# A change to a kernel

A Trainium2 kernel in raw Bass. Each change is traced through the code before it is run; then its result is given, and at the end why.

## The inputs

The reference program's inputs, by name, type and shape:

~~~text
L0_attn_x: float32 [2, 1024, 128]
L0_attn_ln_l_g: float32 [128]
L0_attn_ln_l_b: float32 [128]
L0_attn_ln_g_g: float32 [128]
L0_attn_ln_g_b: float32 [128]
L0_attn_wl_in: float32 [384, 128]
L0_attn_bl_in: float32 [384]
L0_attn_wl_out: float32 [128, 128]
L0_attn_bl_out: float32 [128]
L0_attn_wg_in: float32 [384, 128]
L0_attn_bg_in: float32 [384]
L0_attn_wg_out: float32 [128, 128]
L0_attn_bg_out: float32 [128]
L0_ffn_index_b: int32 [256]
L0_ffn_index_t: int32 [256]
L0_ffn_sw1: float32 [64, 128]
L0_ffn_sb1: float32 [64]
L0_ffn_sw2: float32 [64, 128]
L0_ffn_sb2: float32 [64]
L0_ffn_sw3: float32 [128, 64]
L0_ffn_sb3: float32 [128]
L0_ffn_s_ln_g: float32 [64]
L0_ffn_s_ln_b: float32 [64]
L0_ffn_sg_w: float32 [1, 128]
L0_ffn_sg_b: float32 [1]
L0_ffn_eg_w: float32 [8, 128]
L0_ffn_eg_b: float32 [8]
L0_ffn_exp_bias: float32 [8]
L0_ffn_ew1: float32 [8, 64, 128]
L0_ffn_eb1: float32 [8, 64]
L0_ffn_ew2: float32 [8, 64, 128]
L0_ffn_eb2: float32 [8, 64]
L0_ffn_ew3: float32 [8, 128, 64]
L0_ffn_eb3: float32 [8, 128]
L0_ffn_sel_ln_g: float32 [64]
L0_ffn_sel_ln_b: float32 [64]
L1_attn_w_q: float32 [16, 64, 128]
L1_attn_w_k: float32 [16, 64, 128]
L1_attn_w_v: float32 [16, 64, 128]
L1_attn_w_o: float32 [128, 1024]
L1_ffn_gate_w: float32 [128, 8]
L1_ffn_w1: float32 [8, 128, 512]
L1_ffn_b1: float32 [8, 512]
L1_ffn_w2: float32 [8, 512, 128]
L1_ffn_b2: float32 [8, 128]
L2_attn_ln_w: float32 [2, 128]
L2_attn_ln_b: float32 [2, 128]
L2_attn_Wk: float32 [2, 128, 128]
L2_attn_Wv: float32 [2, 128, 128]
L2_attn_Wr: float32 [2, 128, 128]
L2_attn_Wo: float32 [2, 128, 128]
L2_ffn_wg1: float32 [128, 32]
L2_ffn_bg1: float32 [32]
L2_ffn_wg2: float32 [32, 8]
L2_ffn_w_in: float32 [8, 128, 256]
L2_ffn_w_out: float32 [8, 256, 128]
L3_attn_Wq: float32 [16, 128, 8]
L3_attn_Wk: float32 [16, 128, 8]
L3_attn_Wv: float32 [16, 128, 8]
L3_attn_gn_weight: float32 [128]
L3_attn_gn_bias: float32 [128]
L3_attn_Wout: float32 [128, 128]
L3_ffn_Wg: float32 [128, 8]
L3_ffn_W1: float32 [8, 128, 256]
L3_ffn_b1: float32 [8, 256]
L3_ffn_W2: float32 [8, 256, 128]
L3_ffn_b2: float32 [8, 128]
~~~

## The kernel

This version passes the check below. Parts that the changes do not touch are left out, as marked.

~~~python
from contextlib import ExitStack
import concourse.bass as bass
from concourse import mybir
F32 = mybir.dt.float32
I32 = mybir.dt.int32
BF16 = mybir.dt.bfloat16
ALU = mybir.AluOpType
ACT = mybir.ActivationFunctionType
AX = mybir.AxisListType
P = 128
D = 128
B = 2
T = 1024
NT = B * T // P
TB = T // P
GT = 4
NG = NT // GT
GW = GT * P
NE = 8
EPS = 1e-5
class Steps:
    def __init__(self, eng, sem):
        self.eng, self.sem, self.base, self.k, self.turn, self.per = eng, sem, 0, 0, None, 0
    def done(self, ins):
        ins.then_inc(self.sem, 1)
        self.k += 1
        at = self.base + self.k
        self.eng.wait_ge(self.sem, at if self.turn is None else self.turn * self.per + at)
    def loop(self, turn, per, first=0):
# ... lines 30 to 33 left out
class Core:
    def __init__(self, nc, ctx):
        self.nc, self.ctx, self.shared = nc, ctx, {}
        self.x = self.sb("x", [P, NT, D])
        self.xn = self.sb("xn", [P, NT, D])
        self.xnT = self.sb("xnT", [P, NT * P])
        self.acc = self.sb("acc", [P, NT, D])
        self.ident = self.sb("ident", [P, P])
        self.stat = self.sb("stat", [P, NT, 6])
        self.small = self.sb("small", [P, 24, NT])
# ... lines 44 to 50 stand in the diff
        self.arena = self.sb("arena", [P, 19840])
        h, glowT, route = carve(self.arena, (2, GW), (NT * P,), (6, NT * NE))
        self.moe_h, self.glowT = h, glowT[0:32, :]
# ... lines 54 to 57 left out
    def sb(self, name, shape, dt=F32):
        return self.ctx.enter_context(self.nc.sbuf_tensor(name, shape, dt))
# ... lines 60 to 62 left out
        sem, start = self.shared[name]
# ... lines 64 to 67 left out
    def sem(self, name):
        return self.ctx.enter_context(self.nc.semaphore(name))
def carve(area, *shapes):
    at, out = 0, []
    for shape in shapes:
        n = 1
        for s in shape:
            n *= s
        v = area[:, at:at + n]
        if len(shape) == 2:
            v = v.rearrange("p (a b) -> p a b", b=shape[1])
        elif len(shape) == 3:
            v = v.rearrange("p (a b c) -> p a b c", b=shape[1], c=shape[2])
        out.append(v)
        at += n
    assert at <= area.shape[1], at
    return out
# ... lines 85 to 87 left out
    for _ in range(3):
# ... lines 89 to 91 left out
def token_stats(dve, k, g):
    stat, x = k.stat.rearrange("p t c -> p (t c)"), k.x.rearrange("p t d -> p (t d)")
    for j in range(GT):
        ins = dve.bn_stats(stat[:, bass.ds(g * (GT * 6) + j * 6, 6)], x[:, bass.ds(g * GW + j * D, D)])
    k.stats_given = True
    return ins
def row_stats(dve, st, src, stat, n, width, sm, inner=False, given=False):
# ... lines 99 to 102 left out
    mean, rstd, d, v, t, v2, r2 = (sm[:, k, 0:n] for k in range(7))
# ... lines 104 to 113 left out
    rsqrt(dve, st, v2, rstd, t)
    if inner:
        st.done(dve.tensor_tensor(d, rstd, rstd, ALU.mult))
# ... lines 117 to 119 left out
        st.done(dve.tensor_tensor(rstd, rstd, r2, ALU.mult))
    return mean, rstd
class Signal:
    def __init__(self, sem, start):
        self.sem, self.start = sem, start
    def at(self, n):
        return self.start + n
class Norm:
    def __init__(self, k, n):
# ... lines 129 to 142 stand in the diff
        st.done(ins)
def norm_tensor(pe, k, s):
    for g in range(NG):
        pe.wait_ge(s.rows.sem, s.rows.at(g + 1))
        if g >= 2:
            pe.wait_ge(s.ready.sem, s.ready.at(g - 1))
        for j in range(GT):
            ins = pe.transpose(k.ps[:, 6 + g % 2, j * P:(j + 1) * P], k.xn[:, g * GT + j, :], k.ident[:, :])
        ins.then_inc(s.turned.sem, 1)
def norm_scalar(act, k, s, scale=None, bias=None):
    for g in range(NG):
        act.wait_ge(s.turned.sem, s.turned.at(g + 1))
        dst, src = k.xnT[:, g * GW:(g + 1) * GW], k.ps[:, 6 + g % 2, :]
        if scale is None:
            ins = act.activation(dst, src, ACT.Copy)
        else:
            ins = act.activation(dst, src, ACT.Identity, bias=bias, scale=scale)
# ... lines 160 to 162 left out
        self.norm = Norm(k, n)
        self.nf, self.func, self.w, self.gate = nf, func, w, gate
# ... lines 165 to 171 left out
        self.hidden = k.counted("moe_hidden", NG * NE * nf)
        self.y_mm = k.counted("moe_y_mm", NG * NE * nf)
        self.y_used = k.counted("moe_y_used", NG * NE)
def moe_tensor(pe, k, s):
# ... lines 176 to 178 left out
    if s.gate == "gelu":
        for g in range(NG):
            pe.wait_ge(s.norm.ready.sem, s.norm.ready.at(g + 1))
# ... lines 182 to 184 left out
    pe.wait_ge(s.norm.ready.sem, s.norm.ready.at(NG))
# ... lines 186 to 188 left out
        ins = pe.matmul(k.ps[:, 4, t * NE:(t + 1) * NE], lhs, rhs, start=True, stop=True)
    ins.then_inc(s.logits.sem, 1)
    nf, S = s.nf, NE * s.nf
    with pe.Fori(0, NG) as g:
        def hidden(i):
            pe.wait_ge(s.hidden.sem, s.hidden.at(g * S + i + 1))
            e, f = divmod(i, nf)
            pe.matmul(k.ps[:, i % 2, :], w.w1[:, e, f * P:(f + 1) * P], k.xnT[:, bass.ts(g, GW)],
                      start=True, stop=True).then_inc(s.hidden_mm.sem, 1)
        hidden(0)
        for i in range(S):
# ... lines 200 to 202 left out
            pe.wait_ge(s.hidden.sem, s.hidden.at(g * S + i + 3))
# ... lines 204 to 210 left out
def moe_scalar(act, k, s):
    w = s.w
    act.wait_ge(w.loaded, w.loads)
    if s.hidden.start == 0:
        act.sem_inc(s.hidden.sem, 2)
# ... lines 216 to 223 left out
    S = NE * s.nf
    with act.Fori(0, NG) as g:
        for i in range(S):
# ... lines 227 to 229 left out
            act.activation(w.h[:, i % 2, :], k.ps[:, i % 2, :], s.func, **kw).then_inc(s.hidden.sem, 1)
def moe_vector(dve, st, k, s):
# ... lines 232 to 237 left out
    R = k.route
    lg = k.ps[:, 4, 0:NT * NE].rearrange("p (t e) -> p t e", e=NE)
    m1, m2, i1, tot = (k.small[:, 8 + q, :] for q in range(4))
    def wide(v):
        return v.unsqueeze(2).broadcast_to([P, NT, NE])
# ... lines 243 to 250 left out
    dve.tensor_tensor(R[:, 4], R[:, 0], wide(m1), ALU.subtract).then_inc(s.gap.sem, 1)
# ... lines 252 to 258 left out
    dve.tensor_tensor(k.comb[:, :, :], R[:, 2], wide(tot), ALU.mult).then_inc(s.routed.sem, 1)
# ... lines 260 to 262 left out
    S = NE * s.nf
    with dve.Fori(0, NG) as g:
        st.loop(g, NE * (w.b2 is not None) + 2)
        for e in range(NE):
            dve.wait_ge(s.y_used.sem, s.y_used.at(g * NE + e + 2))
            if w.b2 is not None:
                for j in range(GT):
                    acc, gate = k.acc[:, bass.ds(g * GT + j, 1), :], k.comb[:, bass.ds(g * GT + j, 1), e]
# ... lines 271 to 287 left out
class Causal:
    HEADS, DH = 16, 64
# ... lines 290 to 295 left out
        self.norm, self.w = Norm(k, n), w
# ... lines 297 to 323 left out
def causal_pool(pool, k, s):
    w = s.w
    pool.wait_ge(w.loaded, w.loads)
    pool.wait_ge(s.norm.rows.sem, s.norm.rows.at(1))
# ... lines 328 to 336 left out
def causal_tensor(pe, k, s):
    w, U = s.w, s.U
    norm_tensor(pe, k, s.norm)
    pe.wait_ge(s.norm.ready.sem, s.norm.ready.at(NG))
    def project(what, g, pair, b, bank):
        at = b * T + g * GW
# ... lines 343 to 350 left out
    def scores(f, b, u):
# ... lines 352 to 357 left out
        for i, qt, _, width in s.spans(u):
            for c in range(0, width, GW):
                n = min(GW, width - c)
                for h in range(2):
                    rows = slice(64 * h, 64 * h + 64)
# ... lines 363 to 372 left out
        for i, (_, kt, m, at) in enumerate(s.quads(u)):
# ... lines 374 to 381 left out
    def values(f, b, qts, first=False):
# ... lines 383 to 398 left out
    def output(n, pair):
        pe.wait_ge(s.o_out, n + 1)
        pe.wait_ge(s.wo_slice, pair + 1)
        for j in range(GT):
            for h in range(2):
                rows = slice(64 * h, 64 * h + 64)
# ... lines 405 to 408 left out
    def pair(p, first=False, last=False):
# ... lines 410 to 460 left out
    pair(0, first=True)
# ... lines 462 to 466 left out
def causal_scalar(act, k, s):
# ... lines 468 to 473 left out
    def exp(f, b, u, first=False):
        for h in range(2):
# ... lines 476 to 478 left out
            src = k.ps[:, 2 * h:2 * h + 2, :].rearrange("p a b -> p (a b)")
# ... lines 480 to 484 left out
        for i, (qt, a, m, _) in enumerate(s.quads(u)):
# ... lines 486 to 495 left out
    def pair(p, first=False, last=False):
# ... lines 497 to 517 left out
    pair(0, first=True)
# ... lines 519 to 522 left out
def causal_vector(dve, st, k, s):
    U = s.U
    norm_vector(dve, st, k, s.norm)
    def kv_copy(what, f, b, g, bank):
# ... lines 527 to 529 left out
        else:
            tiles = b * TB + g * GT
            ins = dve.tensor_copy(s.v[:, tiles:tiles + GT, :], k.ps[:, bank, :].rearrange("p (j d) -> p j d", d=P))
        ins.then_inc(s.kv_out, 1)
    def negmax(f, u):
        for h in range(2):
            dve.wait_ge(s.scores, 2 * (f * U + u) + (h + 1))
            src = k.ps[:, 2 * h:2 * h + 2, :].rearrange("p a b -> p (a b)")
# ... lines 538 to 541 left out
        for i, (qt, a, m, _) in enumerate(s.quads(u)):
# ... lines 543 to 557 left out
    def pair(p, first=False, last=False):
# ... lines 559 to 577 left out
    pair(0, first=True)
# ... lines 579 to 587 left out
        ins = token_stats(dve, k, g)
# ... lines 589 to 592 left out
        self.norm = Norm(k, n)
# ... lines 594 to 641 left out
    norm_vector(dve, st, k, None, dst=s.h)
    st.done(dve.memset(s.decay[:, :], s.DECAY))
    for i in range(s.LAYERS):
        norm_vector(dve, st, k, s.norms[i], src=s.h)
# ... lines 646 to 668 left out
class Retention:
    DH = 8
    CHUNKS = NT // B
    def __init__(self, k, n, w):
        self.norm, self.w = Norm(k, n), w
# ... lines 674 to 693 left out
        (self.qm, self.kT, self.qd, self.v, self.kd, self.oT, self.vm, self.S, self.KV, self.gr, self.gs) = carve(
            k.arena, (4, NT * P), (NT * P,), (NT * P,), (NT, P), (NT, P), (NT * P,), (2, 544), (P,), (P,),
            (NG * 6,), (10, B))
# ... lines 697 to 701 left out
def retention_pool(pool, k, s):
    pool.wait_ge(s.norm.ready.sem, s.norm.ready.at(NG))
    pool.memset(s.vm[:, :, :], 0.0).then_inc(s.cleared, 1)
def retention_tensor(pe, k, s):
# ... lines 706 to 708 left out
    for g in range(NG):
        bank, cols = 4 * (g % 2), slice(g * GW, (g + 1) * GW)
        pe.wait_ge(s.norm.ready.sem, s.norm.ready.at(NG if g >= 1 else 1))
# ... lines 712 to 719 left out
        for at, rhs in ((bank + 2, w.wk), (bank + 3, w.wv)):
# ... lines 721 to 725 left out
    def scores(n):
        pe.wait_ge(s.masked, 4 * (n // GT + 1))
        for half in range(2):
# ... lines 729 to 733 left out
            for j in range(2):
                rows = slice(64 * half + 32 * j, 64 * half + 32 * j + 32)
                pe.matmul(k.ps[:, 2 * (i % 3) + j, :], s.kT[rows, n * P:(n + 1) * P],
                          s.qm[rows, :, n * P:(n + 1) * P], start=True, stop=True,
                          tile_position=(rows.start, 0)).then_inc(s.scores, 1)
# ... lines 739 to 772 left out
def retention_scalar(act, k, s):
# ... lines 774 to 776 left out
    for g in range(NG):
        act.wait_ge(s.qd_out, g + 1)
        for m in range(4):
            act.activation(s.qm[:, m, g * GW:(g + 1) * GW], s.qd[:, g * GW:(g + 1) * GW], ACT.Copy,
                           scale=w.rows[:, m:m + 1]).then_inc(s.masked, 1)
    def spread(n):
# ... lines 783 to 786 left out
        dst = s.vm[:, n % 2, :].rearrange("p (m x) -> p m x", x=P + 8)[:, :, 0:P]
# ... lines 788 to 796 left out
def retention_vector(dve, st, k, s):
# ... lines 798 to 800 left out
    def tiles(v):
        return v.rearrange("p (j d) -> p j d", d=P)
    def every(v, n):
        return v[:, :].unsqueeze(1).broadcast_to([P, n, P])
    for g in range(NG):
# ... lines 806 to 816 left out
        dve.tensor_copy(s.v[:, g * GT:(g + 1) * GT, :], tiles(k.ps[:, bank + 3, :])).then_inc(s.kv_out, 1)
# ... lines 818 to 842 left out
    G = s.gs
    parts = s.gr.rearrange("p (b g o c) -> p b (g o) c", b=B, o=2, c=3)
    mean, var, dm = G[:, 0, :], G[:, 1, :], G[:, 2, :]
    d4 = s.KV[:, 0:4 * B].rearrange("p (b c) -> p b c", c=4)
    st.done(dve.tensor_reduce(dm, parts[:, :, :, 1], AX.X, ALU.add))
    dve.tensor_scalar(mean, dm, 0.25, None, ALU.mult).then_inc(s.sums, 1)
# ... lines 849 to 866 left out
    for b in range(B):
        o = s.oT[:, b * T:(b + 1) * T]
        dve.tensor_scalar(o, o, G[:, 8, b:b + 1], G[:, 9, b:b + 1], ALU.mult, ALU.add).then_inc(s.normed, 1)
    for g in range(NG):
        dve.wait_ge(s.y_mm, g + 1)
        x = k.x[:, g * GT:(g + 1) * GT, :]
        dve.tensor_tensor(x, k.ps[:, g, :].rearrange("p (j d) -> p j d", d=D), x, ALU.add)\
            .then_inc(s.y_used, 1)
        dve.wait_ge(s.y_used, g + 1)
        ins = token_stats(dve, k, g)
    st.done(ins)
class L0Moe:
    H, M = 64, 256
    MT = M // P
    def __init__(self, k, n, w):
        self.norm, self.w = Norm(k, n), w
        self.onehot = k.counted("l0_onehot", NT + 4)
        self.u_mm = k.counted("l0_u_mm", NG)
        self.u_out = k.counted("l0_u_out", NG)
        self.gathered = k.counted("l0_gathered", 1)
# ... lines 887 to 895 left out
        self.sig = k.counted("l0_sig", 3)
        self.pre = k.counted("l0_pre", 1)
        self.e_mm = k.counted("l0_e_mm", 1)
        self.e_out = k.counted("l0_e_out", 1)
        self.scattered = k.counted("l0_scattered", 2)
# ... lines 901 to 909 stand in the diff
    for q in range(NE // 2):
        ins = pe.matmul(k.ps[0:NE, 1, 0:D], w.bsel[:, q, :], w.ew3[:, q, :], start=(q == 0), stop=(q == NE // 2 - 1))
    ins.then_inc(w.prep_mm, 1)
def prepare_vector(dve, st, k, w):
    dve.wait_ge(w.loaded, w.loads)
    st.done(dve.memset(w.sb_rows[:, :], 1.0))
    st.done(dve.tensor_scalar(w.sb_rows[:, :], w.sb_rows[:, :], w.ln[:, 1:2], None, ALU.mult))
    st.done(dve.tensor_scalar(w.bsel[:, :, :], w.bmask[:, :, :], w.ln[:, 3:4], None, ALU.mult))
# ... lines 918 to 935 stand in the diff
    for m in range(s.MT):
        pool.iota(s.hotT[:, m, :], pattern=[[1, NT * P]], base=0, channel_multiplier=0,
                  allow_small_or_imprecise_dtypes=True).then_inc(s.onehot.sem, 1)
        pool.wait_ge(s.onehot.sem, s.onehot.at(NT + 2 * m + 1))
        pool.tensor_scalar(s.hotT[:, m, :], s.hotT[:, m, :], w.numberc[:, m:m + 1], None, ALU.is_equal)\
            .then_inc(s.onehot.sem, 1)
def l0moe_tensor(pe, k, s):
    w = s.w
    norm_tensor(pe, k, s.norm)
    if s.first:
        prepare_tensor(pe, k, w)
        pe.wait_ge(w.prep, 2)
    for g in range(NG):
        pe.wait_ge(s.norm.ready.sem, s.norm.ready.at(g + 1))
        for j in range(GT):
            t = g * GT + j
            ins = pe.matmul(k.ps[:, g, j * P:(j + 1) * P], k.xnT[:, t * P:(t + 1) * P], w.sw12[:, :],
                            start=True, stop=True)
        ins.then_inc(s.u_mm.sem, 1)
    pe.wait_ge(s.norm.rows.sem, s.norm.rows.at(NG))
    for t in range(NT):
        pe.wait_ge(s.onehot.sem, s.onehot.at(t + 1))
        ins = pe.matmul(k.ps[:, 4, 0:s.M], k.xn[:, t, :], s.hot[:, t, :], start=(t == 0), stop=(t == NT - 1))
# ... lines 959 to 966 left out
        ins = pe.matmul(k.ps[:, 5, m * 9:m * 9 + 9], s.xmT[:, m * P:(m + 1) * P], w.score[:, :],
                        start=True, stop=True)
    ins.then_inc(s.m_mm.sem, 1)
    def turn(src, n):
        for q in range(2):
            for j in range(4):
                i = 4 * q + j
                ins = pe.transpose(k.ps[:, 6 + q, j * P:(j + 1) * P],
                                   src[:, 2 * i:2 * i + 2, :].rearrange("p a b -> p (a b)"), k.ident[:, :])
            ins.then_inc(s.zT_ps.sem, 1)
    pe.wait_ge(s.z.sem, s.z.at(1))
    pe.wait_ge(s.norm.ready.sem, s.norm.ready.at(NG))
    turn(s.z_sb, 0)
    pe.wait_ge(s.zT.sem, s.zT.at(2))
    pe.wait_ge(s.m_out.sem, s.m_out.at(1))
    for q in range(2):
        for t in range(8 * q, 8 * q + 8):
            j = t % 8 // 2
            rows = slice(64 * (t % 2), 64 * (t % 2) + 64)
            ins = pe.matmul(k.ps[:, 2 * (t % 2) + q, j * P:(j + 1) * P], s.zTs[rows, (t // 2) * P:(t // 2 + 1) * P],
                            w.sw3g[rows, :], start=True, stop=True)
        ins.then_inc(s.s_mm.sem, 1)
# ... lines 989 to 995 stand in the diff
    for m in range(s.MT):
        for q in range(NE // 2):
            pe.matmul(k.ps[:, 5, m * P:(m + 1) * P], s.zTs[:, (4 * m + q) * P:(4 * m + q + 1) * P],
                      w.ew3g[:, q, :], start=(q == 0), stop=False)
        ins = pe.matmul(k.ps[:, 5, m * P:(m + 1) * P], s.cT[0:NE, m * P:(m + 1) * P], w.B3[:, :],
# ... lines 1001 to 1004 left out
    pe.wait_ge(s.onehot.sem, s.onehot.at(NT + 2 * s.MT))
    for t in range(NT):
        for m in range(s.MT):
            ins = pe.matmul(k.ps[:, t // 2, 256 * (t % 2):256 * (t % 2) + P + 2],
                            s.hotT[:, m, t * P:(t + 1) * P], s.scat[:, m, :],
                            start=(m == 0), stop=(m == s.MT - 1))
        if t % (NT // 2) == NT // 2 - 1:
            ins.then_inc(s.scattered.sem, 1)
def l0moe_scalar(act, k, s):
    norm_scalar(act, k, s.norm)
    act.wait_ge(s.u_out.sem, s.u_out.at(NG))
    act.activation(s.s[:, :, :], s.u[:, :, 0:s.H], ACT.Silu).then_inc(s.silu.sem, 1)
    act.wait_ge(s.gathered.sem, s.gathered.at(1))
    act.activation(s.xmT, k.ps[:, 4, 0:s.M], ACT.Copy).then_inc(s.xm.sem, 1)
    act.wait_ge(s.m_out.sem, s.m_out.at(1))
    act.activation(s.rt[:, 1, :], s.rt[:, 0, :], ACT.Sigmoid).then_inc(s.sig.sem, 1)
    act.wait_ge(s.z.sem, s.z.at(1))
    act.activation(s.s[:, :, :], s.um[:, :, 0:s.H], ACT.Silu).then_inc(s.silu.sem, 1)
# ... lines 1023 to 1026 left out
    act.activation(s.mix[:, 2, :], s.mix[:, 1, :], ACT.Exp).then_inc(s.sig.sem, 1)
    act.activation(s.mix[:, 3, :], s.mix[:, 1, :], ACT.Exp, scale=-1.0).then_inc(s.sig.sem, 1)
    act.wait_ge(s.s_mm.sem, s.s_mm.at(2))
    for q in range(2):
        act.wait_ge(s.zT_ps.sem, s.zT_ps.at(q + 3))
        act.activation(s.zTs[:, q * 512:(q + 1) * 512], k.ps[:, 6 + q, :], ACT.Copy).then_inc(s.zT.sem, 1)
    act.wait_ge(s.zT_ps.sem, s.zT_ps.at(5))
# ... lines 1034 to 1056 stand in the diff
        dve.tensor_tensor(s.um[:, 8 * m:8 * m + 8, :].rearrange("p a b -> p (a b)"),
                          k.ps[:, 2 * m:2 * m + 2, :].rearrange("p a b -> p (a b)"), w.eb12[:, :], ALU.add)
    dve.tensor_tensor(s.rt[:, 0, :].rearrange("p (m e) -> p m e", e=9),
                      k.ps[:, 5, 0:18].rearrange("p (m e) -> p m e", e=9),
                      w.score_b[:, :].unsqueeze(1).broadcast_to([P, s.MT, 9]), ALU.add).then_inc(s.m_out.sem, 1)
    MT, R = s.MT, s.rt
    dve.wait_ge(s.sig.sem, s.sig.at(1))
    def by_e(row, lo=0, n=NE):
        return R[:, row, :].rearrange("p (m e) -> p m e", e=9)[:, :, lo:lo + n]
    def wide(v, n=NE):
        return v.unsqueeze(2).broadcast_to([P, MT, n])
    best, diff, ea, eb, w0, w1 = (s.mix[:, i, :] for i in range(6))
    st.done(dve.tensor_tensor(by_e(2), by_e(1, 1), w.exp_b[:, :].unsqueeze(1).broadcast_to([P, MT, NE]), ALU.add))
    st.done(dve.tensor_reduce(best, by_e(2), AX.X, ALU.max))
    st.done(dve.tensor_tensor(by_e(3), by_e(2), wide(best), ALU.is_equal))
    st.done(dve.scalar_tensor_tensor(by_e(3), by_e(3), -float(NE), k.iota8[:, 0:MT, :], ALU.mult, ALU.add))
    st.done(dve.tensor_reduce(best, by_e(3), AX.X, ALU.min))
    st.done(dve.tensor_tensor(by_e(4), by_e(3), wide(best), ALU.is_equal))
    st.done(dve.tensor_tensor(by_e(5), by_e(4), by_e(1, 1), ALU.mult))
# ... lines 1076 to 1092 stand in the diff
            dve.tensor_tensor(s.so[:, 8 * q + odd:8 * q + 8:2, :],
                              k.ps[:, 2 * odd + q, :].rearrange("p (j d) -> p j d", d=P),
                              w.b3[:, :].unsqueeze(1).broadcast_to([P, GT, P]), ALU.add).then_inc(s.s_out.sem, 1)
    dve.tensor_scalar(s.scat[:, :, P], w0, -1.0, None, ALU.add)
    dve.memset(s.scat[:, :, P + 1], 1.0)
    dve.wait_ge(s.e_mm.sem, s.e_mm.at(1))
    dve.tensor_copy(s.scat[:, :, 0:P], k.ps[:, 5, 0:s.M].rearrange("p (m d) -> p m d", d=P)).then_inc(s.e_out.sem, 1)
    cols = k.ps[:, :, :].rearrange("p a (b c) -> p a b c", c=256)
    for half in range(2):
        tiles, banks = slice(half * (NT // 2), (half + 1) * (NT // 2)), slice(4 * half, 4 * half + 4)
        wsum, count, f, r = (s.tot[:, i, tiles] for i in range(4))
# ... lines 1104 to 1108 left out
        st.done(dve.reciprocal(r, count))
# ... lines 1110 to 1124 left out
class Full:
    HEADS, DH = 16, 8
    ROWS = 9 * DH
    MAX_ROW = 96
    QH = T // GW
    RING, SLOTS, PHASES = 3, 4, HEADS * B
    TURNS = PHASES // SLOTS
    MAXIMA = TB * QH
    STEP = MAXIMA + 1
    LOADS, MAX_LOADS = 2 * 3 + 1, 3
    def __init__(self, k, n, w):
        self.norm, self.w, self.n = Norm(k, n), w, n
# ... lines 1137 to 1144 left out
        self.zeroed = k.sem(f"{n}_zeroed")
# ... lines 1146 to 1165 left out
        self.biased = k.sem(f"{n}_biased")
# ... lines 1167 to 1171 left out
        self.stack = stacks.bitcast(BF16).rearrange("p (s c n) -> p s c n", s=self.SLOTS, c=2)
# ... lines 1173 to 1182 left out
    def item(self, t, q, i, alone=False):
        at = (4 if not alone else 0) if i is None else i + (i >= 4 and q != -2)
        if t is None:
            number = at + (self.MAXIMA if q == -1 else 0)
            return number, number % self.RING, number - self.RING + 1
        place = self.STEP * q + at
        number = t * (self.STEP * self.SLOTS) + (self.MAXIMA + self.STEP + place)
        return number, place % self.RING, number - (1 if place < 2 else self.RING - 1)
def full_sync(sp, k, s):
    def store(b):
        for c in range(2):
            sp.wait_ge(s.parts, 2 * b + c + 1)
            sp.dma_start(s.dram[c][:, :, b * T:(b + 1) * T].rearrange("i p n -> p i n"),
                         s.split[:, c, :, b * T:(b + 1) * T]).then_inc(s.stored[b], 16)
    def load(slot, head, b):
        sp.dma_start(s.stack[s.MAX_ROW:s.MAX_ROW + 3, slot, 0, :], s.stack[s.MAX_ROW + 3:s.MAX_ROW + 6, slot, 0, :])\
            .then_inc(s.stacked[slot], 16)
        for i in range(3):
            rows = s.stack[3 * i * s.DH:3 * (i + 1) * s.DH, slot, :, :]
            channels = s.dram[0][i, bass.ds(head * s.DH, s.DH), b * T:(b + 1) * T]
            sp.dma_start(rows[:, 0, :], channels.unsqueeze(0).broadcast_to([3, s.DH, T])).then_inc(s.stacked[slot], 16)
            sp.dma_start(rows[:, 1, :], s.dram[1][:, bass.ds(head * s.DH, s.DH), b * T:(b + 1) * T])\
                .then_inc(s.stacked[slot], 16)
    def max_rows(n, slot):
        sp.wait_ge(s.max_parts, n + 1)
# ... lines 1208 to 1210 left out
    def turn(t, last=False):
        for q in range(s.SLOTS):
            if not (last and q == s.SLOTS - 1):
                max_rows(t * s.SLOTS + (q + 1), (q + 1) % s.SLOTS)
            if not last:
                sp.wait_ge(s.scores, t * (s.SLOTS * TB) + (q + 1) * TB)
                load(q, (t + 1) * (s.SLOTS // B) + q // B, q % B)
    for b in range(B):
        store(b)
        sp.wait_ge(s.stored[b], 16 * 2)
        if b == 0:
            sp.wait_ge(s.zeroed, 1)
# ... lines 1223 to 1225 left out
    max_rows(0, 0)
    with sp.Fori(0, s.TURNS - 1) as t:
        turn(t)
# ... lines 1229 to 1241 stand in the diff
    pool.wait_ge(s.zeroed, 2)
    own = Steps(pool, s.pool_steps)
    lap = 16 * (s.LOADS + s.MAX_LOADS)
# ... lines 1245 to 1250 left out
    def max_parts(n, number, place):
        a, b, c = (s.nmT[0:TB, place, i, :] for i in range(3))
        full, r, zero = s.nmf[0:TB, :], s.nmr[0:TB, :], k.zeros[0:TB, 0:P]
        pool.wait_ge(s.ring_free, number + 1)
        own.done(pool.tensor_tensor(a, full, zero, ALU.add))
        own.done(pool.tensor_tensor(r, full, a, ALU.subtract))
        own.done(pool.tensor_tensor(b, r, zero, ALU.add))
        pool.tensor_tensor(c, r, b, ALU.subtract).then_inc(s.max_parts, 1)
        pool.wait_ge(s.max_parts, n + 1)
    def divide(n, head, b):
        pool.wait_ge(s.divisor, n + 1)
        pool.tensor_tensor(s.acc[:, b * TB:(b + 1) * TB, bass.ds(head * s.DH, s.DH)], s.sums[:, :, 0:s.DH],
                           s.rsum[:, :].unsqueeze(2).broadcast_to([P, TB, s.DH]), ALU.mult).then_inc(s.normalized, 1)
        pool.wait_ge(s.normalized, n + 1)
    def turn(t, first=False, last=False):
        for q in range(s.SLOTS):
# ... lines 1267 to 1269 left out
            if not (last and q == s.SLOTS - 1):
                if q == 0 and not first:
                    pool.wait_ge(s.stacked[s.SLOTS - 1], t * lap)
                if q:
                    pool.wait_ge(s.stacked[q - 1], t * lap + lap)
# ... lines 1275 to 1280 stand in the diff
        own.loop(t, s.SLOTS * 3, first=1)
        turn(t)
    own.end(s.TURNS - 1)
    turn(s.TURNS - 1, last=True)
    divide(s.PHASES - 1, s.HEADS - 1, B - 1)
def full_tensor(pe, k, s):
    w = s.w
    pe.wait_ge(w.loaded, w.loads)
    norm_tensor(pe, k, s.norm)
    for c in range(2):
        for g in range(NG):
            pe.wait_ge(s.norm.ready.sem, s.norm.ready.at(g + 1))
# ... lines 1293 to 1305 left out
        ins = pe.matmul(k.ps[:, 4, 4 * c:4 * c + 4], w.wl[:, c, :], s.xl, start=True, stop=True)
# ... lines 1307 to 1312 left out
    def by_query(t, q, i, slot, laps):
        _, bank, free = s.item(t, q, i)
# ... lines 1315 to 1319 left out
        pe.matmul(k.ps[:, bank, :], s.stack[:, slot, 0, qt * P:(qt + 1) * P],
                  s.stack[:, slot, 1, half * GW:(half + 1) * GW], start=True, stop=True).then_inc(s.ring_full, 1)
    def turn_max(t, q, n, alone=False):
        _, bank, free = s.item(t, q, None, alone)
        pe.wait_ge(s.negmax, n + 1)
        pe.wait_ge(s.ring_free, free)
        pe.transpose(k.ps[0:TB, bank, 0:P], s.nm, k.ident[:, :]).then_inc(s.ring_full, 1)
# ... lines 1327 to 1335 left out
    def values(n, m, place, first=False):
# ... lines 1337 to 1354 left out
    def turn(t, first=False, last=False):
# ... lines 1356 to 1379 left out
    turn(0, first=True)
# ... lines 1381 to 1404 left out
def full_scalar(act, k, s):
    w = s.w
    act.wait_ge(w.loaded, w.loads)
    for g in range(NG):
        act.wait_ge(s.norm.turned.sem, s.norm.turned.at(g + 1))
# ... lines 1410 to 1415 left out
        act.activation(k.xnT[:, g * GW:(g + 1) * GW], k.ps[:, 6 + g % 2, :], ACT.Identity,
                       bias=w.cols[:, 1:2], scale=w.cols[:, 0:1]).then_inc(s.norm.ready.sem, 1)
# ... lines 1418 to 1426 left out
        ins = act.activation(s.qkv[:, c, :], k.ps[:, 4, 4 * c:4 * c + 4], ACT.Identity,
                             bias=(w.scaled[:, 1:2], w.cols[:, 8:9], w.cols[:, 9:10])[c],
                             scale=(s.DH ** -0.5, 1.0, 1.0)[c])
# ... lines 1430 to 1432 left out
    def o_copy(n, first=False):
# ... lines 1434 to 1437 left out
    def turn(t, first=False):
# ... lines 1439 to 1450 left out
    turn(0, first=True)
# ... lines 1452 to 1458 left out
def full_vector(dve, st, k, s):
    w = s.w
    dve.wait_ge(w.loaded, w.loads)
# ... lines 1462 to 1467 stand in the diff
            src, r = (s.q32, s.k32)[c][:, cols], s.r32[:, c * T:(c + 1) * T]
            dve.wait_ge(s.q_out, c * NG + (b + 1) * (NG // B))
            if b:
                dve.wait_ge(s.parts, c + 1)
            a, b_, c_ = (s.split[:, c, i, cols] for i in range(3))
            st.done(dve.tensor_copy(a, src))
            st.done(dve.tensor_tensor(r, src, a, ALU.subtract))
            st.done(dve.tensor_copy(b_, r))
            dve.tensor_tensor(c_, r, b_, ALU.subtract).then_inc(s.parts, 1)
# ... lines 1477 to 1481 left out
    def bij(row):
        return s.loc[:, row, :].rearrange("p (b i j) -> p b i j", b=B, i=2)
    def by_query(c):
        return s.qkv[:, c, :].rearrange("p (b i) -> p b i", b=B).unsqueeze(3).broadcast_to([P, B, 2, 2])
# ... lines 1486 to 1490 left out
    tot = s.loc[:, 5, 0:4].rearrange("p (b i) -> p b i", b=B)
# ... lines 1492 to 1494 left out
    dve.tensor_tensor(bij(2), bij(1), top.unsqueeze(3).broadcast_to([P, B, 2, 2]), ALU.subtract).then_inc(s.local, 1)
# ... lines 1496 to 1504 left out
    def piece(t, q, i, place):
        number, bank, _ = s.item(t, q, i)
        qt, half = divmod(i, s.QH)
        dve.wait_ge(s.ring_full, number + 1)
# ... lines 1509 to 1515 left out
    def max_out(t, q, n, alone=False):
        number, bank, _ = s.item(t, q, None, alone)
        dve.wait_ge(s.ring_full, number + 1)
# ... lines 1519 to 1522 left out
    def sums(n, first=False):
# ... lines 1524 to 1530 left out
        dve.reciprocal(s.rsum[:, :], s.sums[:, :, s.DH]).then_inc(s.divisor, 1)
    def turn(t, first=False, last=False):
        for q in range(s.SLOTS):
# ... lines 1534 to 1536 left out
            if not (last and q == s.SLOTS - 1):
                start, _, _ = s.item(t, q, 0)
# ... lines 1539 to 1554 left out
    turn(0, first=True)
# ... lines 1556 to 1559 left out
    dve.wait_ge(s.biased, 1)
    for g in range(NG):
        dve.wait_ge(s.y_mm, g + 1)
        x = k.x[:, g * GT:(g + 1) * GT, :]
        dve.tensor_tensor(x, k.ps[:, 4 + g, :].rearrange("p (j d) -> p j d", d=D), x, ALU.add).then_inc(s.y_used, 1)
        dve.wait_ge(s.y_used, g + 1)
        ins = token_stats(dve, k, g)
    st.done(ins)
class Weights:
# ... lines 1569 to 1572 left out
    def load(self, eng, dst, src):
        eng.dma_start(dst, src).then_inc(self.loaded, 16)
        self.loads += 16
def moe_weights(k, name, nf, h, b1, b2, gate, area=None):
# ... lines 1577 to 1580 left out
    w.w1, = carve(w.area1, (NE, F))
# ... lines 1582 to 1590 left out
    else:
        w.gate = k.sb(f"{name}_gate", [P, NE])
    return w
def build(nc, ins, out, plan):
    with ExitStack() as ctx:
# ... lines 1596 to 1603 left out
        A2.kvr, A2.wo, A2.ln = k.sb("l2a_kvr", [P, 2, 3, D]), k.sb("l2a_wo", [P, 2, D]), k.sb("l2a_ln", [P, 2, 2])
        A3 = Weights(k, "l3a")
        (A3.wq, A3.wk, A3.wv, A3.wo, A3.mask, A3.kinv, A3.qdec, A3.kdec, A3.block, A3.average, A3.rows, A3.gC,
         A3.gn) = carve(L1w.area2, (P,), (P,), (P,), (D,), (P,), (P,), (P,), (P,), (P,), (P,), (4,), (1,), (2,))
        F0 = Weights(k, "l0f")
        F0.sw12, F0.ew12, F0.score = k.sb("l0_sw12", [P, P]), k.sb("l0_ew12", [P, 1024]), k.sb("l0_score", [P, 9])
        F0.ub, F0.eb12, F0.score_b, F0.exp_b = k.sb("l0_ub", [P, P]), k.sb("l0_eb12", [P, 1024]), k.sb("l0_score_b", [P, 9]), k.sb("l0_exp_b", [P, NE])
        F0.sw3g, F0.ew3g, F0.b3, F0.B3 = k.sb("l0_sw3g", [P, D]), k.sb("l0_ew3g", [P, 4, D]), k.sb("l0_b3", [P, D]), k.sb("l0_B3", [NE, D])
        F0.number, F0.numberc, F0.tokens = k.sb("l0_number", [P, 256]), k.sb("l0_numberc", [P, 2]), k.sb("l0_tokens", [P, NT])
# ... lines 1613 to 1618 stand in the diff
        A0.block, A0.bo, A0.blo, A0.scaled = k.sb("l0a_block", [P, P]), k.sb("l0a_bo", [P, D]), k.sb("l0a_blo", [1, D]), k.sb("l0a_scaled", [P, 2])
        stages = []
        for n, name in enumerate(plan):
            if name == "l1ffn":
                stages.append(("moe", Moe(k, f"s{n}", 4, ACT.Gelu, L1w, "lin")))
            if name == "l1attn":
                stages.append(("causal", Causal(k, f"s{n}", A1)))
                stages[-1][1].views(k)
            if name == "l2attn":
                stages.append(("mix", Mix(k, f"s{n}", A2)))
            if name == "l3attn":
                stages.append(("retention", Retention(k, f"s{n}", A3)))
            if name == "l0ffn":
                stages.append(("l0moe", L0Moe(k, f"s{n}", F0)))
                stages[-1][1].first = n == 0
            if name == "l0attn":
                stages.append(("full", Full(k, f"s{n}", A0)))
            if name == "l2ffn":
                stages.append(("moe", Moe(k, f"s{n}", 2, ACT.Gelu, L2w, "gelu")))
            if name == "l3ffn":
                stages.append(("moe", Moe(k, f"s{n}", 2, ACT.Relu, L3w, "lin")))
        out_sem, x_done = k.sem("out"), k.sem("x_done")
        tiles = lambda a: a.rearrange("b (t p) d -> p (b t) d", p=P)
# ... lines 1642 to 1654 stand in the diff
                yield A0, dst[:], ins[f"l0a_{m}"]
            yield A0, A0.bo[:], ins["l0a_bo"].broadcast_to([P, D])
            yield A2, A2.kvr[:, :, :, :], ins["l2_kvr"]
            yield A2, A2.wo[:, :, :], ins["l2_wo"]
            yield A2, A2.ln[:, :, :], ins["l2_ln"]
            for m, dst in (("wq", A3.wq), ("wk", A3.wk), ("wv", A3.wv), ("wo", A3.wo), ("mask", A3.mask),
                           ("kinv", A3.kinv), ("qdec", A3.qdec), ("kdec", A3.kdec), ("block", A3.block),
                           ("average", A3.average), ("rows", A3.rows), ("gC", A3.gC), ("gn", A3.gn)):
                yield A3, dst[:], ins[f"l3_{m}"]
            for m, dst in (("wq", A1.wq), ("wk", A1.wk), ("wv", A1.wv), ("wo", A1.wo)):
                yield A1, dst[:, :], ins[f"l1_{m}"]
            for w, n in ((L1w, "l1"), (L2w, "l2"), (L3w, "l3")):
                yield w, w.w1[:, :, :], ins[f"{n}_w1"]
                yield w, w.w2[:, :, :, :], ins[f"{n}_w2"]
                if n != "l2":
                    yield w, w.b1[:, :], ins[f"{n}_b1"]
                    yield w, w.b2[:, :, :], ins[f"{n}_b2"].unsqueeze(0).broadcast_to([P, NE, D])
                    yield w, w.gate[:, :], ins[f"{n}_gate"]
# ... lines 1673 to 1677 left out
        late = [q for q in todo if q[0] is A3 or q[0] is L3w]
        todo = [q for q in todo if not any(q is r for r in late)]
        for w, _, _ in todo + late:
            w.loads += 16
# ... lines 1682 to 1688 stand in the diff
                if kind == "full":
                    full_sync(sp, k, s)
            used = [s for kind, s in stages if kind == "moe" and s.w is L1w]
            if used:
                sp.wait_ge(used[-1].y_used.sem, used[-1].y_used.at(2 + NG * NE))
            sp.wait_ge(L1w.loaded, L1w.loads)
            for w, dst, src in late:
                sp.dma_start(dst, src).then_inc(w.loaded, 16)
            for w in (A0, F0, A1, A2, A3, L1w, L2w, L3w):
                sp.wait_ge(w.loaded, w.loads)
            sp.wait_ge(x_done, 1)
            sp.dma_start(tiles(out), k.x[:, :, :]).then_inc(out_sem, 16)
            sp.wait_ge(out_sem, 16)
        @block.gpsimd
        def _(pool):
            pool.memset(k.ident[:, :], 0.0).then_inc(k.consts, 1)
# ... lines 1705 to 1707 left out
            pool.affine_select(out=k.ident[:, :], in_=k.ident[:, :], compare_op=ALU.not_equal, fill=1.0,
# ... lines 1709 to 1717 left out
            for kind, s in stages:
# ... lines 1719 to 1722 left out
                if kind == "l0moe":
                    l0moe_pool(pool, k, s)
                if kind == "full":
                    full_pool(pool, k, s)
# ... lines 1727 to 1734 stand in the diff
                if kind == "causal":
                    causal_tensor(pe, k, s)
                if kind == "full":
                    full_tensor(pe, k, s)
                if kind == "l0moe":
                    l0moe_tensor(pe, k, s)
                if kind == "mix":
                    mix_tensor(pe, k, s)
                if kind == "retention":
# ... lines 1744 to 1749 stand in the diff
                if kind == "causal":
                    causal_scalar(act, k, s)
                if kind == "full":
                    full_scalar(act, k, s)
                if kind == "l0moe":
                    l0moe_scalar(act, k, s)
                if kind == "mix":
                    mix_scalar(act, k, s)
                if kind == "retention":
                    retention_scalar(act, k, s)
# ... lines 1760 to 1769 stand in the diff
                if kind == "causal":
                    causal_vector(dve, st, k, s)
                if kind == "full":
                    full_vector(dve, st, k, s)
                if kind == "l0moe":
                    l0moe_vector(dve, st, k, s)
                if kind == "mix":
# ... lines 1777 to 1780 left out
def layout(a):
    import numpy as np
    out = {"x": a["L0_attn_x"]}
    def mixture(n, w1, w2, b1=None, b2=None):
        e, d, f = w1.shape
        out[f"{n}_w1"] = w1.transpose(1, 0, 2)
        out[f"{n}_w2"] = w2.reshape(e, f // P, P, d).transpose(2, 0, 1, 3)
        if b1 is not None:
# ... lines 1789 to 1807 left out
    rows = np.repeat(gamma, dh)
# ... lines 1809 to 1855 left out
    arrays, ins = {}, {}
# ... lines 1857 to 1859 left out
        ins[name] = nc.dram_tensor(f"in_{name}", a.shape, mybir.dt.from_np(a.dtype), kind="ExternalInput").ap()
# ... lines 1861 to 1864 left out
~~~

## The check

Each version is built for the chip and then run in the instruction-level simulator with its race detector on. The run must end, and the outputs must be finite and agree with the reference within bounds. A version can fail by a data race, a semaphore race, a deadlock, NaN or inf, wrong values, a read of memory that it has not written, or a refusal by the build. The simulator fills memory that was never written with NaN and refuses most reads of bytes that still belong to an earlier tile.

## Change 1, to the kernel above

~~~diff
--- before.py
+++ after.py
@@ -44,7 +44,7 @@
         self.ps = ctx.enter_context(nc.psum_tensor("ps", [P, 8, 512], F32))
         self.stats_given = False
         self.steps_sem = self.sem("dve_steps")
-        self.x_in = self.sem("x_in")
+        self.x_in = [self.sem(f"x_in{g}") for g in range(NG)]
         self.consts = self.sem("consts")
         self.comb = self.sb("comb", [P, NT, NE])
         self.iota8 = self.sb("iota8", [P, NT, NE])
@@ -129,14 +129,18 @@
         self.rows = k.counted("rows_normed", NG)
         self.turned = k.counted("turned", NG)
         self.ready = k.counted("xT_ready", NG)
-def norm_vector(dve, st, k, s, inner=False, src=None, dst=None):
+def norm_vector(dve, st, k, s, inner=False, src=None, dst=None, beside=False):
     src = k.x if src is None else src
     dst = k.xn if dst is None else dst
     mean, rstd = row_stats(dve, st, src, k.stat, NT, D, k.small, inner, given=k.stats_given)
     k.stats_given = False
     for t in range(NT):
-        ins = dve.tensor_scalar(dst[:, t, :], src[:, t, :], mean[:, t:t + 1], rstd[:, t:t + 1],
-                                ALU.subtract, ALU.mult)
+        if beside:
+            ins = dve.scalar_tensor_tensor(dst[:, t, :], src[:, t, :], mean[:, t:t + 1],
+                                           rstd[:, t:t + 1].broadcast_to([P, D]), ALU.subtract, ALU.mult)
+        else:
+            ins = dve.tensor_scalar(dst[:, t, :], src[:, t, :], mean[:, t:t + 1], rstd[:, t:t + 1],
+                                    ALU.subtract, ALU.mult)
         if s is not None and t % GT == GT - 1:
             ins.then_inc(s.rows.sem, 1)
     if s is None:
@@ -901,9 +905,9 @@
         (self.hot, self.hotT, self.u, self.um, self.s, self.z_sb, self.so, self.zTs, self.xmT) = carve(
             k.arena, (NT, self.M), (self.MT, NT * P), (NT, P), (NT, P), (NT, self.H), (NT, self.H),
             (NT, D), (NT * self.H,), (self.M,))
-        self.cT, self.scat, self.rt, self.mix, self.tot = carve(
+        self.cT, self.scat, self.rt, self.mix, self.tot, self.gate = carve(
             k.acc.rearrange("p t d -> p (t d)"), (self.MT * P,), (self.MT, P + 2), (12, self.MT * 9), (8, self.MT),
-            (4, NT))
+            (4, NT), (self.MT, NE))
 def prepare_tensor(pe, k, w):
     pe.wait_ge(w.prep, 1)
     pe.matmul(k.ps[:, 0, 0:D], w.sb_rows[0:64, :], w.sw3[0:64, :], start=True, stop=True)
@@ -918,18 +922,23 @@
     dve.engine_nop().then_inc(w.prep, 1)
     dve.tensor_scalar(w.sw3g[:, :], w.sw3[:, :], w.ln[:, 0:1], None, ALU.mult)
     dve.tensor_scalar(w.ew3g[:, :, :], w.ew3[:, :, :], w.ln[:, 2:3], None, ALU.mult)
-    st.done(dve.tensor_copy(w.tmp[:, :], w.ib[:, :]))
-    st.done(dve.scalar_tensor_tensor(w.number[:, :], w.tmp[:, :], float(T), w.it[:, :], ALU.mult, ALU.add))
-    st.done(dve.tensor_copy(w.tmpc[:, :], w.ibc[:, :]))
-    st.done(dve.scalar_tensor_tensor(w.numberc[:, :], w.tmpc[:, :], float(T), w.itc[:, :], ALU.mult, ALU.add))
     dve.wait_ge(w.prep_mm, 1)
     dve.tensor_tensor(w.b3[:, :], k.ps[:, 0, 0:D], w.b3[:, :], ALU.add)
     st.done(dve.tensor_tensor(w.B3[:, :], k.ps[0:NE, 1, 0:D], w.B3[:, :], ALU.add))
     dve.engine_nop().then_inc(w.prep, 1)
+def number_vector(dve, st, w):
+    dve.wait_ge(w.indices, 16 * 5)
+    dve.tensor_copy(w.tmp[:, :], w.ib[:, :])
+    st.done(dve.tensor_copy(w.tmpc[:, :], w.ibc[:, :]))
+    dve.scalar_tensor_tensor(w.number[:, :], w.tmp[:, :], float(T), w.it[:, :], ALU.mult, ALU.add)
+    dve.scalar_tensor_tensor(w.numberc[:, :], w.tmpc[:, :], float(T), w.itc[:, :], ALU.mult, ALU.add)\
+        .then_inc(w.numbered, 1)
+    dve.wait_ge(w.numbered, 1)
 def l0moe_pool(pool, k, s):
     w = s.w
-    pool.wait_ge(s.norm.rows.sem, s.norm.rows.at(1))
-    pool.wait_ge(w.prep, 2)
+    if not s.first:
+        pool.wait_ge(s.norm.rows.sem, s.norm.rows.at(1))
+    pool.wait_ge(w.numbered, 1)
     for t in range(NT):
         pool.tensor_scalar(s.hot[:, t, :], w.number[:, :], w.tokens[:, t:t + 1], None, ALU.is_equal)\
             .then_inc(s.onehot.sem, 1)
@@ -989,7 +998,7 @@
     pe.wait_ge(s.z.sem, s.z.at(2))
     turn(s.z_sb, 2)
     for m in range(s.MT):
-        ins = pe.transpose(k.ps[0:NE, 4, m * P:(m + 1) * P], s.rt[:, 8 + m, 0:NE], k.ident[:, :])
+        ins = pe.transpose(k.ps[0:NE, 4, m * P:(m + 1) * P], s.gate[:, m, :], k.ident[:, :])
     ins.then_inc(s.zT_ps.sem, 1)
     pe.wait_ge(s.zT.sem, s.zT.at(5))
     pe.wait_ge(s.pre.sem, s.pre.at(1))
@@ -1034,23 +1043,25 @@
     act.activation(s.cT[0:NE, :], k.ps[0:NE, 4, 0:s.M], ACT.Copy).then_inc(s.zT.sem, 1)
 def l0moe_vector(dve, st, k, s):
     w = s.w
-    norm_vector(dve, st, k, s.norm)
+    norm_vector(dve, st, k, s.norm, beside=True)
     if s.first:
         prepare_vector(dve, st, k, w)
     for g in range(NG):
         dve.wait_ge(s.u_mm.sem, s.u_mm.at(g + 1))
         dve.tensor_tensor(s.u[:, g * GT:(g + 1) * GT, :], k.ps[:, g, :].rearrange("p (j d) -> p j d", d=P),
                           w.ub[:, :].unsqueeze(1).broadcast_to([P, GT, P]), ALU.add).then_inc(s.u_out.sem, 1)
-    def hidden(n, u):
+    def hidden(n, u, gate=None):
         dve.wait_ge(s.silu.sem, s.silu.at(n + 1))
         if n == 1:
             dve.wait_ge(s.zT_ps.sem, s.zT_ps.at(2))
         st.done(dve.tensor_tensor(s.z_sb[:, :, :], s.s[:, :, :], u[:, :, s.H:], ALU.mult))
         mean, rstd = row_stats(dve, st, s.z_sb, k.stat, NT, s.H, k.small)
-        for i in range(NT):
-            ins = dve.tensor_scalar(s.z_sb[:, i, :], s.z_sb[:, i, :], mean[:, i:i + 1], rstd[:, i:i + 1],
-                                    ALU.subtract, ALU.mult)
-        return ins
+        if gate is not None:
+            st.done(dve.tensor_tensor(rstd, rstd, gate(), ALU.mult))
+        def tokens(v):
+            return v.unsqueeze(2).broadcast_to([P, NT, s.H])
+        st.done(dve.tensor_tensor(s.z_sb[:, :, :], s.z_sb[:, :, :], tokens(mean), ALU.subtract))
+        return dve.tensor_tensor(s.z_sb[:, :, :], s.z_sb[:, :, :], tokens(rstd), ALU.mult)
     hidden(0, s.u).then_inc(s.z.sem, 1)
     dve.wait_ge(s.m_mm.sem, s.m_mm.at(1))
     for m in range(s.MT):
@@ -1076,17 +1087,15 @@
     st.done(dve.tensor_reduce(best, by_e(5), AX.X, ALU.add))
     st.done(dve.tensor_tensor(diff, best, by_e(1, 0, 1).rearrange("p m e -> p (m e)"), ALU.subtract))
     dve.engine_nop().then_inc(s.pre.sem, 1)
-    st.done(hidden(1, s.um))
-    dve.wait_ge(s.sig.sem, s.sig.at(3))
-    st.done(dve.tensor_scalar(w0, ea, 1.0, None, ALU.add))
-    st.done(dve.reciprocal(w0, w0))
-    st.done(dve.tensor_scalar(w1, eb, 1.0, None, ALU.add))
-    st.done(dve.reciprocal(w1, w1))
-    st.done(dve.tensor_tensor(R[:, 8:8 + MT, 0:NE], by_e(4), wide(w1), ALU.mult))
-    for m in range(MT):
-        z = s.z_sb[:, 8 * m:8 * m + 8, :]
-        ins = dve.tensor_tensor(z, z, R[:, 8 + m, 0:NE].unsqueeze(2).broadcast_to([P, NE, s.H]), ALU.mult)
-    ins.then_inc(s.z.sem, 1)
+    def gate():
+        dve.wait_ge(s.sig.sem, s.sig.at(3))
+        dve.tensor_scalar(w0, ea, 1.0, None, ALU.add)
+        st.done(dve.tensor_scalar(w1, eb, 1.0, None, ALU.add))
+        dve.reciprocal(w0, w0)
+        st.done(dve.reciprocal(w1, w1))
+        st.done(dve.tensor_tensor(s.gate, by_e(4), wide(w1), ALU.mult))
+        return s.gate.rearrange("p m e -> p (m e)")
+    hidden(1, s.um, gate).then_inc(s.z.sem, 1)
     for q in range(2):
         dve.wait_ge(s.s_mm.sem, s.s_mm.at(q + 1))
         for odd in range(2):
@@ -1229,13 +1238,6 @@
     turn(s.TURNS - 1, last=True)
 def full_pool(pool, k, s):
     pool.wait_ge(s.w.loaded, s.w.loads)
-    pool.wait_ge(s.norm.rows.sem, s.norm.rows.at(NG))
-    pool.tensor_tensor(k.x[:, :, :], k.x[:, :, :], s.w.bo[:, :].unsqueeze(1).broadcast_to([P, NT, D]), ALU.add)\
-        .then_inc(s.biased, 1)
-    pool.wait_ge(s.biased, 1)
-    pool.memset(s.stack[64:P, :, :, :], 0.0).then_inc(s.biased, 1)
-    pool.wait_ge(s.biased, 2)
-    pool.memset(s.stack[s.MAX_ROW:s.MAX_ROW + 3, :, 1, :], 1.0).then_inc(s.zeroed, 1)
     pool.wait_ge(s.v_out, NG)
     pool.wait_ge(s.zeroed, 1)
     pool.memset(s.vs[:, :, :, :], 1.0).then_inc(s.zeroed, 1)
@@ -1275,6 +1277,8 @@
                 max_parts(n + 1, s.item(t, q, None, last and q == s.SLOTS - 2)[0], (q + 1) % 2)
             if not begin:
                 divide(n - 1, t * (s.SLOTS // B) + (q - 1) // B, (q - 1) % B)
+    pool.tensor_tensor(k.x[:, :, :], k.x[:, :, :], s.w.bo[:, :].unsqueeze(1).broadcast_to([P, NT, D]), ALU.add)\
+        .then_inc(s.biased, 1)
     max_parts(0, s.item(None, -1, None)[0], 0)
     turn(0, first=True)
     with pool.Fori(1, s.TURNS - 1) as t:
@@ -1462,6 +1466,8 @@
     st.done(dve.tensor_scalar(w.scaled[:, 0:1], w.cols[:, 4:5], s.DH ** -0.5, None, ALU.mult))
     dve.tensor_scalar(w.scaled[:, 1:2], w.cols[:, 7:8], s.DH ** -0.5, None, ALU.mult).then_inc(s.biased_q, 1)
     norm_vector(dve, st, k, s.norm, inner=True)
+    st.done(dve.memset(s.stack[64:P, :, :, :], 0.0))
+    dve.memset(s.stack[s.MAX_ROW:s.MAX_ROW + 3, :, 1, :], 1.0).then_inc(s.zeroed, 1)
     for b in range(B):
         for c in range(2):
             cols = slice(b * T, (b + 1) * T)
@@ -1613,6 +1619,7 @@
         F0.sw3, F0.ew3, F0.sb_rows, F0.bsel, F0.bmask, F0.ln, F0.tmp, F0.tmpc, ib, it, ibc, itc = carve(
             k.arena, (D,), (4, D), (P,), (4, NE), (4, NE), (4,), (256,), (2,), (256,), (256,), (2,), (2,))
         F0.ib, F0.it, F0.ibc, F0.itc = (v.bitcast(I32) for v in (ib, it, ibc, itc))
+        F0.indices, F0.numbered = k.sem("l0_indices"), k.sem("l0_numbered")
         F0.prep, F0.prep_mm = k.sem("l0_prep"), k.sem("l0_prep_mm")
         A0 = Weights(k, "l0a")
         A0.wg, A0.wl, A0.cols = k.sb("l0a_wg", [P, 4, P]), k.sb("l0a_wl", [P, 4, P]), k.sb("l0a_cols", [P, 10])
@@ -1642,13 +1649,13 @@
         sp = nc.sync
         block = ctx.enter_context(nc.Block())
         def loads():
-            for m, dst in (("sw12", F0.sw12), ("ew12", F0.ew12), ("score", F0.score), ("ew3", F0.ew3), ("B3", F0.B3),
-                           ("ln", F0.ln), ("bmask", F0.bmask), ("tokens", F0.tokens), ("ibc", F0.ibc), ("itc", F0.itc)):
+            for m, dst in (("ln", F0.ln), ("bmask", F0.bmask), ("sw12", F0.sw12), ("ew3", F0.ew3), ("B3", F0.B3),
+                           ("ew12", F0.ew12), ("score", F0.score)):
                 yield F0, dst[:], ins[f"l0_{m}"]
             for half in range(2):
                 yield F0, F0.sw3[64 * half:64 * half + 64, :], ins["l0_sw3"]
             for m, dst in (("ub", F0.ub), ("eb12", F0.eb12), ("score_b", F0.score_b), ("exp_b", F0.exp_b),
-                           ("b3", F0.b3), ("ib", F0.ib), ("it", F0.it)):
+                           ("b3", F0.b3)):
                 row = ins[f"l0_{m}"]
                 yield F0, dst[:], row.broadcast_to([P, row.shape[1]])
             for m, dst in (("wg", A0.wg), ("wl", A0.wl), ("cols", A0.cols), ("block", A0.block), ("blo", A0.blo)):
@@ -1682,7 +1689,8 @@
         @block.sync
         def _(sp):
             for g in range(NG):
-                sp.dma_start(k.x[:, g * GT:(g + 1) * GT, :], tiles(ins["x"])[:, g * GT:(g + 1) * GT, :]).then_inc(k.x_in, 16)
+                sp.dma_start(k.x[:, g * GT:(g + 1) * GT, :], tiles(ins["x"])[:, g * GT:(g + 1) * GT, :])\
+                    .then_inc(k.x_in[g], 16)
             for w, dst, src in todo:
                 sp.dma_start(dst, src).then_inc(w.loaded, 16)
             for kind, s in stages:
@@ -1727,8 +1735,6 @@
         @block.tensor
         def _(pe):
             pe.wait_ge(k.consts, 8)
-            if stages[0][0] != "l0moe":
-                prepare_tensor(pe, k, F0)
             for kind, s in stages:
                 if kind == "moe":
                     moe_tensor(pe, k, s)
@@ -1744,6 +1750,11 @@
                     retention_tensor(pe, k, s)
         @block.scalar
         def _(act):
+            for m, dst in (("ibc", F0.ibc), ("itc", F0.itc), ("tokens", F0.tokens)):
+                act.dma_start(dst[:], ins[f"l0_{m}"]).then_inc(F0.indices, 16)
+            for m, dst in (("ib", F0.ib), ("it", F0.it)):
+                row = ins[f"l0_{m}"]
+                act.dma_start(dst[:], row.broadcast_to([P, row.shape[1]])).then_inc(F0.indices, 16)
             for kind, s in stages:
                 if kind == "moe":
                     moe_scalar(act, k, s)
@@ -1760,10 +1771,12 @@
         @block.vector
         def _(dve):
             st = Steps(dve, k.steps_sem)
-            dve.wait_ge(k.x_in, 16 * NG)
             dve.wait_ge(k.consts, 8)
-            if stages[0][0] != "l0moe":
-                prepare_vector(dve, st, k, F0)
+            number_vector(dve, st, F0)
+            for g in range(NG):
+                dve.wait_ge(k.x_in[g], 16)
+                ins_ = token_stats(dve, k, g)
+            st.done(ins_)
             for kind, s in stages:
                 if kind == "moe":
                     moe_vector(dve, st, k, s)
~~~

### Trace

1. Hunks in order.
 - `x_in` becomes a list of NG = 4 semaphores.
 - `norm_vector` gains `beside`, a `scalar_tensor_tensor` form of the row scaling.
 - `L0Moe` carves `gate` (MT, NE) = (2, 8) from `k.acc`.
 - The number arithmetic leaves `prepare_vector` for `number_vector`, with semaphores `indices` and `numbered`.
 - `l0moe_pool` waits on `numbered` instead of `prep` 2, and on `rows` only when not `first`.
 - The PE transposes `s.gate` into bank 4 instead of `rt` rows 8 and 9.
 - `hidden` uses two wide operations and an optional gate; `gate()` replaces the old tail.
 - `full_pool` loses its first adds and memsets; the `k.x += bo` add moves later, and the stack memsets move to DVE.
 - F0 loads are reordered; five index loads go to the ACT queue on `indices`.
 - The start of the PE and DVE streams loses the `prepare_*` calls for a first stage that is not l0moe; DVE gains `number_vector` and per-group `token_stats`.

2. `x_in`. Each DMA does `.then_inc(k.x_in[g], 16)` and DVE does `dve.wait_ge(k.x_in[g], 16)` for g = 0..3. Each semaphore has one DMA, so 16 means that group has landed, as the Trainium skill (DMA) requires. `token_stats(dve, k, g)` reads `x` columns g*512 to g*512+511, which are that group's four tiles. The last `st.done(ins_)` waits for the last `bn_stats`; `stats_given` is then True and the first `norm_vector` consumes it.

3. `beside`. The operand order is (out, in0, scalar, in1, op0, op1), as in the passing call `by_e(3), by_e(3), -float(NE), k.iota8...`. It gives (src - mean) * rstd, with `rstd[:, t:t+1]` broadcast to [P, D]. Inputs all start at partition 0, so the two-quadrant hazard does not arise. Rows still increment at t = 3, 7, 11, 15.

4. Does the carve fit? `acc` has 16*128 = 2048 columns; 256 + 260 + 216 + 16 + 64 + 16 = 828. It does.

5. The gate path. `gate()` waits `s.sig.at(3)`. ACT makes sig 2 and 3 from `mix[:, 1]`, whose `pre` increment precedes `hidden(1, ...)`; the printed ACT lines before that need only z at 1. Lines 1023 to 1026 are left out. Token t = 8m+e was multiplied by `R[8 + m, e]` and now by gate column 8m+e: the same index. `w0` and `w1` are written, then `st.done` on the second; the skill calls the VectorE queue strict FIFO, so no later reader goes ahead of it, and the reciprocals follow that wait. `s.gate` is finished by its own `st.done` before z reaches 2, and PE waits `s.z.at(2)` before the transposes. The subtract is followed by `st.done`, then the multiply carries the z increment. This part closes.

6. `full_pool`. `biased` now gets one increment, and the printed reader is `dve.wait_ge(s.biased, 1)`. The add on `k.x` is after `pool.wait_ge(s.v_out, NG)`. V is projected from `xnT`, which follows the normed rows, so the norm's reads of `x` are over. DVE adds y only after `biased`. `zeroed` goes 1 by DVE, then 2 by Pool after its wait for 1. The two DVE memsets have `st.done` between them.

7. `number_vector`. Five ACT DMAs of 16 give 80, and the wait is `16 * 5`, all of them. `ib`, `it`, `ibc`, `itc` and `tokens` are covered. `tmp` and `tmpc` precede a `st.done`; `numbered` is raised by the last of the two products.

8. `l0moe_pool` writes `s.hot`. Which bytes are these? `L0Moe` does `carve(k.arena, (NT, self.M), ...)`, and `carve` begins with `at, out = 0, []`. So `hot` is arena columns 0 to 4095, tile t at 256t.
 F0 staging is also `carve(k.arena, (D,), (4, D), (P,), (4, NE), (4, NE), (4,), ...)`: `sw3` 0–127, `ew3` 128–639, `sb_rows` 640–767, `bsel` 768–799, `bmask` 800–831, `ln` 832–835, `tmp` 836–1091, then the rest up to 1607.
 So hot tiles 0 to 3 cover `sw3`, `ew3`, `sb_rows`, `bsel`, `bmask` and `ln`.

9. What ordered the two before? `pool.wait_ge(w.prep, 2)`, raised after `prep_mm` and the DVE reads, so staging was dead. Now take l0ffn as stage 0, with `first` True. Pool waits only `numbered` 1, and DVE raises that before `token_stats`, the norm and `prepare_vector`.
 SP's DMAs of `ln`, `bmask`, `ew3` and `sw3` increment `F0.loaded`, on which Pool has no printed wait here. Pool's t = 0 write to columns 0–255 therefore has no order against the `sw3` and `ew3` DMA writes.
 DVE then does `dve.tensor_scalar(w.sw3g[:, :], w.sw3[:, :], w.ln[:, 0:1], ...)`, and PE reads `w.ew3[:, q, :]` and `w.sw3[0:64, :]`, also unordered against Pool. Pool's later `hot` tiles wait on nothing from those readers.

10. Could something else hold Pool back? PE's gather waits on `onehot`, so Pool leads PE, not the reverse. Lines 1709 to 1717 of the Pool block are left out, but they are unchanged and cannot wait for a preparation that comes after DVE's norm without appearing as the old `prep` wait did. Nothing printed closes the suspicion for that plan.

11. The other plan: stage 0 is not l0moe. Then the removed `prepare_tensor` and `prepare_vector` calls were the printed ones for this case, and `if s.first:` with `first = n == 0` runs neither. `w.sw3g` and `w.ew3g` then have no printed writer: DVE's `tensor_scalar` into them stands only in `prepare_vector`. PE's matmul on `w.sw3g[rows, :]` would read unwritten SBUF. F0's DMAs into the arena would also lose DVE's early `wait_ge(w.loaded, w.loads)`.

12. Which plan is run is not printed. The new `if not s.first`, the early index loads and the F0-first load order fit a plan with l0ffn at stage 0; there step 9 holds on every schedule, since no semaphore path joins `numbered` to F0's staging loads or their readers. In the other plan the unprepared weights give an unwritten read. The arena overlap ranks first: a race detector meets Pool's first `hot` write against SP's staging loads or the DVE and PE reads. The forecast is a data race, with an unwritten read the second possibility.

Verdict before the run: it fails with a data race (chance of passing: 5 in 100).

### Result

The version failed with a data race.

~~~text
RaceCondition: Single-core race (core 0)
WRITE(arena) without proper synchronization with prior op WRITE(arena) that updates l0f_loaded to 64, but this WRITE only waited on l0f_loaded >= 0. The prior op is SDMA packets on HWDGE queue of SP (qSPDynamicHW) engines 0,1,2,3,4,5,6,7,8,9,10,11,12,13,14,15 (#7 on engine 0).
Prior Instruction I-59 :  SP DMACopy out=[dt.float32@arena_set+128:[[19840, 128], [1, 512]]] in=[dt.float32@in_l0_ew3_set:[[512, 128], [1, 512]]] queue=qSPDynamicHW mode=Copy oob_is_err=True cce_op=AluOpType.bypass single_packet=False ant_dge_precooked=True  update:S[l0f_loaded]+=16
Current Instruction I-331 :  PL TensorScalarPtr wait:S[l0_numbered]>=1 out=[dt.float32@arena_set:[[19840, 128], [1, 256]]] in=[dt.float32@l0_number_set:[[256, 128], [1, 256]], dt.float32@l0_tokens_set:[[16, 128], [1, 1]]] op0=AluOpType.is_equal reverse0=False op1=AluOpType.bypass reverse1=False apply_transpose=False is_tensor_scalar_addr=False is_scalar_tensor_tensor=False is_tensor_tensor_scan=False negate_second_output=False  update:S[l0_onehot]++1
~~~

## Trying a fix

Steps 8 and 9 found it: I-59 is SP's `ew3` load, raising `l0f_loaded` to 64, at arena columns 128 to 639. I-331 is Pool's `hot` write at 0 to 255, waiting only for `l0_numbered`. Separate storage cures loads and readers and keeps Pool's early start.

~~~diff
--- before.py
+++ after.py
@@ -1618,5 +1618,5 @@
         F0.number, F0.numberc, F0.tokens = k.sb("l0_number", [P, 256]), k.sb("l0_numberc", [P, 2]), k.sb("l0_tokens", [P, NT])
         F0.sw3, F0.ew3, F0.sb_rows, F0.bsel, F0.bmask, F0.ln, F0.tmp, F0.tmpc, ib, it, ibc, itc = carve(
-            k.arena, (D,), (4, D), (P,), (4, NE), (4, NE), (4,), (256,), (2,), (256,), (256,), (2,), (2,))
+            k.arena[:, 17664:19840], (D,), (4, D), (P,), (4, NE), (4, NE), (4,), (256,), (2,), (256,), (256,), (2,), (2,))
         F0.ib, F0.it, F0.ibc, F0.itc = (v.bitcast(I32) for v in (ib, it, ibc, itc))
         F0.indices, F0.numbered = k.sem("l0_indices"), k.sem("l0_numbered")
~~~

The `L0Moe` arena views end at column 17664. Staging needs 1610 columns and ends at 19274, inside 19840, so Pool's one-hot writes miss its loads and readers. Likely l0ffn is stage 0; otherwise step 11's missing preparation remains. A left-out arena user at those columns, or an order lost where `full_pool` gave up its waits, could also surface. A pass is the likelier result. Chance of passing: 76 in 100.

The patched version passed the check.

The pass confirms that staging at arena columns 17664 to 19273 no longer meets Pool's `hot` writes; the patched version was not run on a chip. The patch cures the fault, adds no wait and keeps Pool's early start. It gives up 1610 columns behind the `L0Moe` views, and the literal 17664 must follow their sizes. The forecast guessed the plan. Where l0ffn is not stage 0, the missing preparation still wants mending; the other hunks are not proven singly.

## Why change 1 failed

The deciding rule is in the message: an engine's overwrite of bytes that an SP DMA writes must be ordered by a semaphore after the DMA's write. The Trainium skill's DMA page likewise makes the completion semaphore the ordering. Before the change `pool.wait_ge(w.prep, 2)` gave it, raised after the loads and the last use of the staging.

A chip would be harmed too (not run): a late load overwrites `hot`, while an early one leaves `ew3` to be overwritten by Pool, likely before `prepare_vector` reads it behind the norm.

The trace in hindsight. Steps 8 and 9 decided it.

Step 8 is false in "the rest up to 1607": `ibc` ends at 1607 and `itc` takes 1608 and 1609. The finding is unaffected. Step 5's "need only z at 1" is too narrow: the printed ACT lines also wait for `u_out`, `gathered` and `m_out`, which does not change its conclusion.

Step 10 argued about left-out Pool lines; the message's `l0f_loaded >= 0` settles that nothing there waited for the loads. Step 12 guessed the plan. The passing run supports it, since with l0ffn later `w.sw3g` has no printed writer.

To carry over. When a wait is swapped for an earlier one so that an engine may start sooner, list every buffer that shares bytes with its outputs, and check that the new semaphore, or another wait that stays, follows the loads and last readers of each. Where none does, move the wait back or give the buffers separate bytes, as the patch did.
